# A change to a kernel

A Trainium2 kernel in Tile for eight cores. Each change is traced through the code before it is run; then its result is given, and at the end why.

## The inputs

From the reference program:

~~~python
kernel_name = 'mk_conv_preact_d2_conv_nhwc128_a2a4be'
~~~

The reference program's inputs, by name, type and shape, before any split over the cores:

~~~text
x: bfloat16 [1, 256, 256, 128]
L0_conv_ln_scale: bfloat16 [128]
L0_conv_ln_bias: bfloat16 [128]
L0_conv_Wq: bfloat16 [128, 128]
L0_conv_Wk: bfloat16 [128, 128]
L0_conv_Wv: bfloat16 [128, 128]
L0_conv_Wb: bfloat16 [128, 4]
L0_conv_Wg: bfloat16 [128, 128]
L0_conv_Wo: bfloat16 [128, 128]
L1_conv_w_in: bfloat16 [512, 128]
L1_conv_conv_w: bfloat16 [256, 1, 3, 3]
L1_conv_conv_b: bfloat16 [256]
L1_conv_x_proj_w: bfloat16 [4, 40, 256]
L1_conv_dt_w: bfloat16 [4, 256, 8]
L1_conv_dt_b: bfloat16 [4, 256]
L1_conv_A_logs: bfloat16 [1024, 16]
L1_conv_Ds: bfloat16 [1024]
L1_conv_ln_w: bfloat16 [256]
L1_conv_ln_b: bfloat16 [256]
L1_conv_w_out: bfloat16 [128, 256]
~~~

## The kernel

This version passes the check below. Parts that the changes do not touch are left out, as marked.

~~~python
import concourse.bass as bass
from concourse import mybir
from concourse.masks import make_identity
from concourse.kernels.custom_comms.mesh import (
    tile_mesh_allgather_device,
    tile_mesh_alltoall_device,
)
from contextlib import ExitStack
F32 = mybir.dt.float32
BF = mybir.dt.bfloat16
ACT = mybir.ActivationFunctionType
ALU = mybir.AluOpType
AX = mybir.AxisListType
RG = [list(range(8))]
NPIX = 65536
def input_shard_spec():
    R = ("core_a", "core_b", "hbm")
    return {
        "x": (None, R, None, None),
        "L1_conv_dt_w": (("core_a", "core_b"), "hbm", None),
        "L1_conv_dt_b": (("core_a", "core_b"), "hbm"),
        "L1_conv_A_logs": (R, None),
        "L1_conv_Ds": (R,),
    }
class K:
    pass
def kernel(tc, ins, outs):
    nc = tc.nc
    S = K()
    S.tc, S.nc, S.ins, S.outs = tc, nc, ins, outs
    S.pid = nc.sync.partition_id()
    D = lambda name, shape, dt=BF: nc.dram_tensor(name, shape, dt)
    S.x1loc = D("x1loc", [32, 256, 128])
    S.x1full = D("x1full", [256, 256, 128])
    S.mtab = D("mtab", [1, 9], F32)
    S.zdr = D("zdr", [128, 64, 256])
    S.snd = [D(f"snd{q}", [8, 168, 2048]) for q in range(4)]
    S.rx = [D(f"rx{q}", [8, 168, 2048]) for q in range(4)]
    S.ysend = [D(f"ysend{q}", [8, 128, 2048]) for q in range(4)]
    S.yrecv = [D(f"yrecv{q}", [8, 128, 2048]) for q in range(4)]
    S.ycs = D("ycs", [8, 32, 32, 256])
    S.ycr = D("ycr", [8, 32, 32, 256])
    with ExitStack() as es:
        S.cp = es.enter_context(tc.sbuf_pool(name="consts", bufs=1))
        consts(S)
        with ExitStack() as e2:
            S.xp = e2.enter_context(tc.sbuf_pool(name="xp", bufs=1))
            layer0(S)
            stage3(S)
        scan_stage(S)
        tail(S)
def a2a(S, dst, src, st):
    tile_mesh_alltoall_device(
        S.tc, dst[:, :, :].rearrange("a b c -> (a b c)"), src[:, :, :].rearrange("a b c -> (a b c)"),
        pattern="R (S c) -> S (R c)", replica_groups=RG, stream=f"s{st}")
def consts(S):
    nc, cp, tc, ins = S.nc, S.cp, S.tc, S.ins
    S.ident = cp.tile([128, 128], BF, name="ident")
    make_identity(nc, S.ident[:])
    S.identF = cp.tile([128, 128], F32, name="identF")
    nc.vector.tensor_copy(out=S.identF[:], in_=S.ident[:])
    S.ones = cp.tile([128, 128], BF, name="ones")
    nc.vector.memset(S.ones[:], 1.0)
    mt = cp.tile([1, 9], F32, name="mt")
    nc.vector.memset(mt[:], 1.0)
    nc.vector.memset(mt[:, 0:1], 0.0)
    nc.vector.memset(mt[:, 8:9], 0.0)
    nc.sync.dma_start(out=S.mtab[:, :], in_=mt[:])
    S.hm = cp.tile([128, 2], F32, name="hm")
    nc.sync.dma_start(out=S.hm[:], in_=S.mtab[0, bass.ds(S.pid, 2)].partition_broadcast(128))
    S.Gm = cp.tile([128, 128], F32, name="Gm")
    with tc.sbuf_pool(name="gmt", bufs=1) as p, tc.psum_pool(name="gmp", bufs=1) as pp:
        E = p.tile([32, 128], F32, name="E")
        nc.vector.memset(E[:], 1.0)
        nc.gpsimd.affine_select(out=E[:], in_=E[:], pattern=[[1, 128]], compare_op=ALU.is_ge, fill=0.0, base=0, channel_multiplier=-4)
        nc.gpsimd.affine_select(out=E[:], in_=E[:], pattern=[[-1, 128]], compare_op=ALU.is_ge, fill=0.0, base=3, channel_multiplier=4)
        g = pp.tile([128, 128], F32, name="g")
        nc.tensor.matmul(g[:], lhsT=E[:], rhs=E[:], start=True, stop=True)
        nc.scalar.mul(out=S.Gm[:], in_=g[:], mul=1.0 / (4.0 * NPIX))
def gn_stats(S, xt, R, M, nm):
    nc, tc = S.nc, S.tc
    with tc.sbuf_pool(name="gn" + nm, bufs=1) as p, tc.psum_pool(name="gnp" + nm, bufs=1) as pp:
        gram = pp.tile([128, 128], F32, name="gram")
        sm = pp.tile([128, 1], F32, name="sm")
# ... lines 85 to 87 left out
        st = p.tile([128, 2], F32, name="st")
        nc.vector.tensor_copy(out=st[:, 0:1], in_=sm[:])
        dg = p.tile([128, 128], F32, name="dg")
        nc.vector.tensor_tensor(out=dg[:], in0=gram[:], in1=S.identF[:], op=ALU.mult)
        nc.vector.tensor_reduce(out=st[:, 1:2], in_=dg[:], axis=AX.X, op=ALU.add)
        ev = p.tile([128, 8, 2], F32, name="ev")
        tile_mesh_allgather_device(tc, ev[:], st[:], "R p f -> S p R f", replica_groups=RG)
        tot = p.tile([128, 2], F32, name="tot")
        nc.vector.tensor_reduce(out=tot[:], in_=ev[:].rearrange("p r f -> p f r"), axis=AX.X, op=ALU.add)
        gp = pp.tile([128, 2], F32, name="gp")
        nc.tensor.matmul(gp[:], lhsT=S.Gm[:], rhs=tot[:], start=True, stop=True)
        mv = p.tile([128, 2], F32, name="mv")
        nc.vector.tensor_copy(out=mv[:], in_=gp[:])
        t = p.tile([128, 1], F32, name="t")
# ... lines 102 to 104 left out
        sd = p.tile([128, 1], F32, name="sd")
# ... lines 106 to 109 left out
def layer0(S):
    nc, tc, ins, xp, cp = S.nc, S.tc, S.ins, S.xp, S.cp
    ident = S.ident
    xt = xp.tile([128, 32, 2, 128], BF, name="xt")
# ... lines 114 to 116 left out
        eng = nc.sync if q % 2 == 0 else nc.scalar
        eng.dma_start(out=xtv[:, q * 8:(q + 1) * 8, :], in_=xin[:, q * 8:(q + 1) * 8, :])
    S.xt = xt
    S.x1 = xp.tile([128, 32, 2, 128], BF, name="x1")
    R1 = cp.tile([128, 1], F32, name="R1")
    M1 = cp.tile([128, 1], F32, name="M1")
    xb = xt[:].rearrange("i h p c -> i (h p) c")
    gn_stats(S, xb, R1, M1, "a")
    with ExitStack() as es:
        en = es.enter_context
        L = en(tc.sbuf_pool(name="l0", bufs=1))
        Wq = L.tile([128, 128], BF, name="Wq")
        Wk = L.tile([128, 128], BF, name="Wk")
        Wv = L.tile([128, 128], BF, name="Wv")
        Wg = L.tile([128, 128], BF, name="Wg")
        Wo = L.tile([128, 128], BF, name="Wo")
        Wb = L.tile([128, 4], BF, name="Wb")
        for t, n in ((Wq, "Wq"), (Wk, "Wk"), (Wv, "Wv"), (Wg, "Wg"), (Wo, "Wo"), (Wb, "Wb")):
            nc.gpsimd.dma_start(out=t[:], in_=ins["L0_conv_" + n][:, :])
        lnc = L.tile([128, 2], BF, name="lnc")
        nc.gpsimd.dma_start(out=lnc[:, 0:1], in_=ins["L0_conv_ln_scale"][:].unsqueeze(1))
        nc.gpsimd.dma_start(out=lnc[:, 1:2], in_=ins["L0_conv_ln_bias"][:].unsqueeze(1))
        lnf = L.tile([128, 2], F32, name="lnf")
        nc.vector.tensor_copy(out=lnf[:], in_=lnc[:])
        qT = L.tile([128, 64, 128], BF, name="qT")
        kT = L.tile([128, 64, 128], BF, name="kT")
        v = L.tile([128, 64, 128], BF, name="v")
        gt = L.tile([128, 64, 128], BF, name="gt")
        bia = L.tile([128, 64, 4], BF, name="bia")
        evb = L.tile([128, 8, 32, 2, 4], BF, name="evb")
        bsb = L.tile([128, 4, 2, 2, 128], BF, name="bsb")
        with ExitStack() as e1:
            e1n = e1.enter_context
            P = e1n(tc.sbuf_pool(name="l0n", bufs=1))
            rbc = P.tile([128, 2, 128], BF, name="rbc")
            with tc.psum_pool(name="rbp", bufs=2) as pp:
                for i, col in enumerate((R1, M1)):
                    w = P.tile([128, 128], F32, name="w")
                    nc.vector.tensor_scalar(out=w[:], in0=S.ones[:], scalar1=col[:, 0:1], scalar2=None, op0=ALU.mult)
                    ps = pp.tile([128, 128], F32, name="ps")
                    nc.tensor.matmul(ps[:], lhsT=w[:], rhs=S.identF[:], start=True, stop=True)
                    nc.vector.tensor_copy(out=rbc[:, i, :], in_=ps[:])
            xg = P.tile([128, 64, 128], BF, name="xg")
            sq = P.tile([128, 64, 128], BF, name="sq")
            s12 = P.tile([128, 2, 64], F32, name="s12")
# ... lines 162 to 168 left out
            mean = P.tile([128, 64], F32, name="mean")
            rstd = P.tile([128, 64], F32, name="rstd")
            t = P.tile([128, 64], F32, name="t")
# ... lines 172 to 180 left out
            zT = P.tile([128, 64, 128], BF, name="zT")
            with tc.psum_pool(name="tp", bufs=2) as tp, tc.psum_pool(name="pj", bufs=4) as pj:
                for q in range(8):
                    ps = tp.tile([128, 8, 128], BF, name="ps")
# ... lines 185 to 187 left out
                pb = pj.tile([128, 64, 4], F32, name="pb", bufs=1)
# ... lines 189 to 192 left out
                for q in range(16):
                    sl = slice(q * 4, q * 4 + 4)
                    for wi, (W, dst) in enumerate(((Wq, qT), (Wk, kT))):
                        ps = pj.tile([128, 4, 128], F32, name="pq")
# ... lines 197 to 201 left out
                    for wi, (W, dst) in enumerate(((Wv, v), (Wg, gt))):
                        ps = pj.tile([128, 4, 128], F32, name="pv", tag="pq")
# ... lines 204 to 209 left out
                for f in range(4):
                    ps = tp.tile([128, 2, 2, 128], BF, name="pbT", tag="ps")
                    for pjj in range(2):
                        for kb in range(2):
                            src = evb[:, :, :, kb, f].rearrange("k r (u p) -> k r u p", p=2)[:, :, :, pjj]
                            bt = P.tile([128, 128], BF, name="bt", bufs=3)
# ... lines 216 to 219 left out
        sp = en(tc.psum_pool(name="sp", bufs=2))
# ... lines 221 to 223 left out
        for h in range(32):
            o = op.tile([128, 2, 4, 32], F32, name="o")
            sums = wk.tile([128, 2, 4], F32, name="sums")
            for hp in range(2):
                Sx = sp.tile([128, 2, 2, 256], F32, name="Sx")
# ... lines 229 to 236 left out
                mx = wk.tile([128, 2, 2], F32, name="mx")
                nc.vector.tensor_reduce(out=mx[:], in_=Sx[:], axis=AX.X, op=ALU.max, negate=True)
                Pm = wk.tile([128, 2, 2, 256], BF, name="Pm")
# ... lines 240 to 242 left out
                pt = ptp.tile([128, 2, 2, 2, 128], BF, name="pt")
# ... lines 244 to 247 left out
                PT = wk.tile([128, 2, 2, 2, 128], BF, name="PT")
# ... lines 249 to 254 left out
            rs = wk.tile([128, 2, 4], F32, name="rs")
            nc.vector.reciprocal(out=rs[:], in_=sums[:])
            og = wk.tile([128, 2, 4, 32], BF, name="og")
            nc.vector.tensor_tensor(out=og[:], in0=o[:], in1=rs[:].unsqueeze(3).to_broadcast([128, 2, 4, 32]), op=ALU.mult)
            og2 = wk.tile([128, 2, 128], BF, name="og2")
            nc.gpsimd.tensor_tensor(out=og2[:], in0=og[:].rearrange("j p f d -> j p (f d)"), in1=gt[:, 2 * h:2 * h + 2, :], op=ALU.mult)
            ogp = mp.tile([128, 2, 128], BF, name="ogp", tag="m")
            for pjj in range(2):
                nc.tensor.transpose(ogp[:, pjj, :], og2[:, pjj, :], ident[:])
            ogT = wk.tile([128, 2, 128], BF, name="ogT")
            nc.vector.tensor_copy(out=ogT[:], in_=ogp[:])
            xo = mp.tile([128, 2, 128], F32, name="xo", tag="m")
# ... lines 267 to 275 left out
    S.R2 = cp.tile([128, 1], F32, name="R2")
    S.M2 = cp.tile([128, 1], F32, name="M2")
    gn_stats(S, S.x1[:].rearrange("i h p c -> i (h p) c"), S.R2, S.M2, "b")
def stage3(S):
    nc, tc, ins, cp = S.nc, S.tc, S.ins, S.cp
    ident = S.ident
    pid = S.pid
    with ExitStack() as es:
        en = es.enter_context
        C = en(tc.sbuf_pool(name="s3", bufs=1))
        wt = C.tile([128, 9, 256], BF, name="wt")
        wz = C.tile([128, 256], BF, name="wz")
        xpj = C.tile([128, 2, 2, 104], BF, name="xpj")
        cb = C.tile([128, 2], F32, name="cb")
        with tc.sbuf_pool(name="s3w", bufs=2) as W, tc.psum_pool(name="s3wp", bufs=2) as wp:
            win = W.tile([128, 4, 128], BF, name="win", bufs=1)
            nc.sync.dma_start(out=win[:], in_=ins["L1_conv_w_in"].rearrange("(b d) c -> d b c", d=128))
            cw = W.tile([128, 2, 9], BF, name="cw", bufs=1)
            nc.sync.dma_start(out=cw[:], in_=ins["L1_conv_conv_w"].rearrange("(b d) o y x -> d b (o y x)", d=128))
            cwf = W.tile([128, 2, 9], F32, name="cwf", bufs=1)
            nc.vector.tensor_copy(out=cwf[:], in_=cw[:])
            cbb = W.tile([128, 2], BF, name="cbb", bufs=1)
            nc.sync.dma_start(out=cbb[:], in_=ins["L1_conv_conv_b"].rearrange("(b d) -> d b", d=128))
            nc.vector.tensor_copy(out=cb[:], in_=cbb[:])
            ps = wp.tile([128, 2, 128], BF, name="psz", tag="ps")
# ... lines 301 to 303 left out
            for b in range(2):
                ws = W.tile([128, 9, 128], BF, name="ws")
                for t in range(9):
                    nc.gpsimd.tensor_scalar(out=ws[:, t, :], in0=win[:, b, :], scalar1=cwf[:, b, t:t + 1], scalar2=None, op0=ALU.mult)
                for t0 in (0, 8):
                    n = min(8, 9 - t0)
                    ps = wp.tile([128, 8, 128], BF, name="psw", tag="ps")
# ... lines 311 to 313 left out
            xw = W.tile([40, 4, 256], BF, name="xw", bufs=1)
            nc.sync.dma_start(out=xw[:], in_=ins["L1_conv_x_proj_w"].rearrange("k r d -> r k d"))
            nc.vector.memset(xpj[:], 0.0)
            for k in range(4):
                ps = wp.tile([128, 2, 40], BF, name="psx", tag="ps")
# ... lines 319 to 322 left out
        RM = C.tile([128, 2, 2], F32, name="RM")
# ... lines 324 to 328 left out
        halo = C.tile([128, 2, 2, 128], BF, name="halo")
        nc.sync.dma_start(out=halo[:, 0], in_=S.x1full[bass.ds(lo, 1)].rearrange("o (i p) c -> i (o p) c", p=2))
        nc.sync.dma_start(out=halo[:, 1], in_=S.x1full[bass.ds(hi, 1)].rearrange("o (i p) c -> i (o p) c", p=2))
        xcol = C.tile([128, 2, 34, 128], BF, name="xcol")
# ... lines 333 to 343 left out
        for img in range(2):
            x2T = C.tile([128, 34, 2, 130], BF, name=f"x2T{img}")
            x2.append(x2T)
            nc.vector.memset(x2T[:, :, :, 0:1], 0.0)
            nc.vector.memset(x2T[:, :, :, 129:130], 0.0)
            def blk(r, p):
                if img == 1:
                    return xcol[:, p, r, :]
                if r == 0:
                    return halo[:, 0, p, :]
                if r == 33:
                    return halo[:, 1, p, :]
                return S.x1[:, r - 1, p, :]
            groups = [(0, 1), (33, 1)] + [(1 + 4 * g, 4) for g in (0, 1, 2, 7, 6, 5, 3, 4)]
            for gi, (r0, n) in enumerate(groups):
                ps = tp.tile([128, 4, 2, 128], BF, name="pst")
# ... lines 360 to 372 left out
        for bi, blkq in enumerate((0, 3, 1, 2)):
            for img in range(2):
                x2T = x2[img]
                xcf = [xcp.tile([128, 2, 1024], BF, name=f"xcf{dh}") for dh in range(2)]
                for dh in range(2):
                    for rh in range(2):
                        rg = blkq * 2 + rh
                        for p in range(2):
                            ps = pc.tile([128, 4, 128], F32, name="psc")
                            first = True
                            for a in range(3):
                                for b in (-1, 0, 1):
# ... lines 385 to 387 left out
                                    nc.tensor.matmul(ps[:], lhsT=wt[:, t, dh * 128:dh * 128 + 128], rhs=x2T[:, rg * 4 + a:rg * 4 + a + 4, q, j0:j0 + 128], start=first, stop=(a == 2 and b == 1))
                                    first = False
                            S.silu1 = nc.scalar.activation(out=xcf[dh][:, p, rh * 512:rh * 512 + 512], in_=ps[:].rearrange("d r i -> d (r i)"), func=ACT.Silu, bias=cb[:, dh:dh + 1])
                dbl = xcp.tile([104, 2048], BF, name="dbl")
                flat = [x[:].rearrange("d a b -> d (a b)") for x in xcf]
                for g in range(4):
                    ps = pd.tile([104, 512], F32, name="psd")
# ... lines 395 to 400 left out
                for dh in range(2):
# ... lines 402 to 404 left out
                    xr = xcp.tile([128, 2048], BF, name="xr")
# ... lines 406 to 409 left out
            if bi == 1:
                a2a(S, S.rx[0], S.snd[0], 0)
                a2a(S, S.rx[3], S.snd[3], 3)
                for r in range(0, 32, 4):
                    zt = zp.tile([128, 8, 256], BF, name="zt")
                    for j in range(4):
                        ps = pc.tile([128, 2, 256], F32, name="psz2", tag="psc")
                        for p in range(2):
                            nc.tensor.matmul(ps[:, p, :], lhsT=x2[0][:, r + j + 1, p, 1:129], rhs=wz[:], start=True, stop=True)
                        S.silu2 = nc.scalar.activation(out=zt[:, 2 * j:2 * j + 2, :], in_=ps[:], func=ACT.Silu)
                    nc.sync.dma_start(out=S.zdr[:, 2 * r:2 * r + 8, :], in_=zt[:])
def scan_stage(S):
    nc, tc, ins = S.nc, S.tc, S.ins
    ident, ones = S.ident, S.ones
    T2, T = 2048, 1024
    G = 2
    NCH = 32
    N = NCH * 16
    pid = S.pid
    rev = pid // 4
    ET = mybir.EngineType
    with ExitStack() as es:
        en = es.enter_context
        cc = en(tc.sbuf_pool(name="scc", bufs=1))
        al = cc.tile([128, 16], BF, name="al")
        nc.sync.dma_start(out=al[:], in_=ins["L1_conv_A_logs"][:, :])
        Acol = cc.tile([128, 16], F32, name="Acol")
        dtbb = cc.tile([128, 1], BF, name="dtbb")
        nc.sync.dma_start(out=dtbb[:], in_=ins["L1_conv_dt_b"].rearrange("k d -> d k"))
        dtb = cc.tile([128, 1], F32, name="dtb")
        nc.vector.tensor_copy(out=dtb[:], in_=dtbb[:])
        dtw = cc.tile([8, 128], BF, name="dtw")
        nc.sync.dma_start(out=dtw[:], in_=ins["L1_conv_dt_w"][0].rearrange("d r -> r d"))
        dsb = cc.tile([128, 1], BF, name="dsb")
        nc.sync.dma_start(out=dsb[:], in_=ins["L1_conv_Ds"][:].unsqueeze(1))
        dsf = cc.tile([128, 1], F32, name="dsf")
        nc.vector.tensor_copy(out=dsf[:], in_=dsb[:])
        dD = cc.tile([128, 128], BF, name="dD")
        nc.vector.tensor_scalar(out=dD[:], in0=ident[:], scalar1=dsf[:], scalar2=None, op0=ALU.mult)
        id64 = cc.tile([128, 64], BF, name="id64")
        nc.vector.tensor_tensor(out=id64[:], in0=ident[:, 0:64], in1=ident[:, 64:128], op=ALU.add)
        idr = cc.tile([128, 64, 8], BF, name="idr")
        nc.vector.tensor_copy(out=idr[:], in_=id64[:].unsqueeze(2).to_broadcast([128, 64, 8]))
        Hs = []
        for n in range(16):
            H = cc.tile([128, 2 + T], BF, name=f"H{n}")
            nc.vector.memset(H[:, T + 1:T + 2], 0.0)
            Hs.append(H)
        chp = en(tc.sbuf_pool(name="chp", bufs=2))
        ch1 = en(tc.sbuf_pool(name="ch1", bufs=1))
        rep = en(tc.sbuf_pool(name="rep", bufs=3))
        wk = en(tc.sbuf_pool(name="wk", bufs=3))
        dgp = en(tc.sbuf_pool(name="dgp", bufs=1))
        lps = en(tc.psum_pool(name="lps", bufs=1))
        yps = en(tc.psum_pool(name="yps", bufs=1))
        mps = en(tc.psum_pool(name="mps", bufs=2))
        H2 = [slice(0, 512), slice(512, 1024)]
        PRO = {5: (2,), 6: (3,), 7: (9,), 8: (0,), 10: (5, 10), 11: (6,), 12: (1,), 13: (4,), 14: (7,)}
        DA = [0, 4, 8, 14, 20, 26, 32]
# ... lines 469 to 471 left out
        def chunk_load(c):
            C = chs[c] = Ch()
            s = c // 4
            C.se = rev * (7 - 2 * s) + s
            C.src = S.rx[c % 4][bass.ds(C.se, 1), :, :].rearrange("o r t -> (o r) t")
            C.xt = ch1.tile([128, 2, T], BF, name="xt")
            nc.sync.dma_start(out=C.xt[:], in_=C.src[0:128, :].rearrange("d (p t) -> d p t", p=2))
            sm = ch1.tile([128, T2], BF, name="sm")
            C.dts, C.bc1 = sm[0:8, :], sm[32:48, :].rearrange("n (p t) -> n p t", p=2)
            C.b2, C.cb = sm[64:80, 0:T], sm[64:80, T:T2]
            nc.sync.dma_start(out=C.dts, in_=C.src[128:136, :])
            nc.sync.dma_start(out=C.bc1[:, 0, :], in_=C.src[136:152, 0:T])
            nc.sync.dma_start(out=C.bc1[:, 1, :], in_=C.src[152:168, 0:T])
            for q in range(2):
                nc.sync.dma_start(out=C.b2.rearrange("n (k q t) -> n q k t", k=8, q=2)[:, q], in_=C.src[136:152, T + q * 512:T + q * 512 + 512].rearrange("n (k t) -> n k t", k=8))
            C.rep = {}
        def rep_load(gi):
            if gi >= N // G:
                return
            c, g = divmod(gi, 16 // G)
            C = chs[c]
            br = rep.tile([128, G, T], BF, name="br")
            cr = rep.tile([128, G, 2, T], BF, name="cr")
            nc.sync.dma_start(out=br[:], in_=C.src[136 + g * G:136 + (g + 1) * G, 0:T].partition_broadcast(128))
            nc.sync.dma_start(out=cr[:], in_=C.src[152 + g * G:152 + (g + 1) * G, :].rearrange("n (p t) -> n p t", p=2).partition_broadcast(128))
            C.rep[g] = (br, cr)
        def pro(c, k):
            C = chs[c]
            if k == 0:
                C.dl = chp.tile([128, 2, T], F32, name="dl")
                C.du = chp.tile([128, 2, T], BF, name="du")
                C.ds = chp.tile([128, T], F32, name="ds")
            if k in (0, 8):
                for q in (0, 1) if k == 0 else (2, 3):
                    pre = mps.tile([128, 512], F32, name="pre")
                    nc.tensor.matmul(pre[:], lhsT=dtw[:], rhs=C.dts[:, q * 512:q * 512 + 512], start=True, stop=True)
                    nc.scalar.activation(out=C.dl[:, q // 2, H2[q % 2]], in_=pre[:], func=ACT.Softplus, bias=dtb[:])
            if k == 8:
                C.dlb = ch1.tile([128, 2, T], BF, name="dlb")
# ... lines 511 to 520 left out
            if k == 9:
                C.Bc = chp.tile([128, 8, 16], BF, name="Bc")
                C.Bf = chp.tile([128, 4, 8], F32, name="Bf")
                pB = mps.tile([128, 8, 16], BF, name="pB", tag="pre")
# ... lines 525 to 529 left out
            if k == 4:
                C.duT = chp.tile([128, 8, 128], BF, name="duT")
                pT = mps.tile([128, 8, 128], BF, name="pT", tag="pre")
# ... lines 533 to 536 left out
            if k == 3:
                C.gd = ch1.tile([128, T], BF, name="gd")
                for q in range(2):
                    gp = mps.tile([128, 512], F32, name="gp", tag="pre")
# ... lines 541 to 545 left out
        def act_aa(i):
            if i >= N:
                return
            C, n = chs[i // 16], i % 16
            X = st[i] = Ch()
            X.C, X.n = C, n
            X.aa = wk.tile([128, 2, T], BF, name="aa", bufs=4)
            nc.scalar.activation(out=X.aa[:], in_=C.dl[:], func=ACT.Exp, scale=Acol[:, n:n + 1])
        def act_P(i):
            if i >= N:
                return
            X = st[i]
            X.P = wk.tile([128, T], F32, name="P", bufs=4)
            nc.scalar.activation(out=X.P[:], in_=X.C.ds[:], func=ACT.Exp, scale=Acol[:, X.n:X.n + 1])
        def bm(i):
            if i >= N:
                return
            X = st[i]
            X.br, X.cr = X.C.rep[X.n // G]
            j = X.n % G
            X.b = wk.tile([128, T], BF, name="b")
            nc.vector.tensor_tensor(out=X.b[:], in0=X.C.du[:, 0, :], in1=X.br[:, j], op=ALU.mult)
        def mm(i):
            if i >= N:
                return
            X = st[i]
            X.m = wk.tile([128, T], BF, name="m")
            nc.vector.tensor_tensor(out=X.m[:], in0=X.aa[:, 1, :], in1=X.b[:], op=ALU.mult)
        def diag(c, h, part):
            C = chs[c]
            if part == 0:
                if h == 0:
                    C.dg = []
                C.dg.append(dgp.tile([128, 8, 64, 8], BF, name=f"dg{h}"))
            ks = slice(4 * part, 4 * part + 4)
            nc.vector.tensor_tensor(
                out=C.dg[h][:, ks], in0=idr[:].unsqueeze(1).to_broadcast([128, 4, 64, 8]),
                in1=C.Bc[:, ks, 8 * h:8 * h + 8].unsqueeze(2).to_broadcast([128, 4, 64, 8]), op=ALU.mult)
        def diag_act(c, lo, hi):
            C = chs[c]
            for e in range(lo, hi):
                j, n = divmod(e, 8)
                nc.scalar.activation(out=C.dg[1][:, 4 + j, :, n], in_=id64[:], func=ACT.Copy, scale=C.Bf[:, j, n:n + 1])
        def q1(i):
            if i >= N:
                return
            X = st[i]
            X.q1 = wk.tile([128, T], BF, name="q1")
            nc.gpsimd.tensor_tensor(out=X.q1[:], in0=X.aa[:, 0, :], in1=X.cr[:, X.n % G, 0, :], op=ALU.mult)
        def Lmm(i):
            if i >= N:
                return
            X = st[i]
            X.L = lps.tile([128, T], F32, name="L")
            for j in range(8):
                for q in range(2):
                    pr = slice(64 * q, 64 * q + 64)
                    nc.tensor.matmul(X.L[:, q * 512 + j * 64:q * 512 + j * 64 + 64], lhsT=X.C.duT[pr, j, :], rhs=X.C.dg[X.n // 8][pr, j, :, X.n % 8], start=(j == 0), stop=False)
            for q in range(2):
                nc.tensor.matmul(X.L[:, H2[q]], lhsT=ident[:], rhs=X.m[:, H2[q]], start=False, stop=True)
        def carry_in(i):
            if i >= N:
                return
            X = st[i]
            X.H = Hs[X.n]
            nc.scalar.copy(out=X.H[:, 1:2], in_=X.H[:, T + 1:T + 2])
        def acc_w(i):
            X, C = st[i], st[i].C
            if X.n == 0:
                C.y2 = yps.tile([128, T], F32, name="y2")
                for q in range(2):
                    nc.tensor.matmul(C.y2[:, H2[q]], lhsT=dD[:], rhs=C.xt[:, 1, H2[q]], start=True, stop=False)
            for q in range(2):
                nc.tensor.matmul(C.y2[:, H2[q]], lhsT=ident[:], rhs=X.w[:, H2[q]], start=False, stop=(X.n == 15))
            if X.n == 15:
                C.yo = ch1.tile([128, 2, T], BF, name="yo")
                nc.scalar.copy(out=C.yo[:, 1, :], in_=C.y2[:])
        def acc_v(i):
            X, C = st.pop(i), chs[i // 16]
            if X.n == 0:
                C.y1 = yps.tile([128, T], F32, name="y1")
                for q in range(2):
                    nc.tensor.matmul(C.y1[:, H2[q]], lhsT=ident[:], rhs=C.gd[:, H2[q]], start=True, stop=False)
                    nc.tensor.matmul(C.y1[:, H2[q]], lhsT=dD[:], rhs=C.xt[:, 0, H2[q]], start=False, stop=False)
            for q in range(2):
                nc.tensor.matmul(C.y1[:, H2[q]], lhsT=ident[:], rhs=X.v[:, H2[q]], start=False, stop=(X.n == 15))
            if X.n == 15:
                nc.scalar.copy(out=C.yo[:, 0, :], in_=C.y1[:])
                nc.sync.dma_start(out=S.ysend[(i // 16) % 4][bass.ds(C.se, 1), :, :].rearrange("o d (p t) -> (o d) p t", p=2), in_=C.yo[:])
        with tc.manual_schedule(engines={ET.Activation, ET.DVE, ET.Pool, ET.PE}):
# ... lines 636 to 657 left out
            for i in range(N):
                c, n = divmod(i, 16)
                X = st[i]
                nc.vector.tensor_tensor_scan(out=X.H[:, 2:], data0=X.P[:], data1=X.L[:], initial=X.H[:, 1:2], op0=ALU.mult, op1=ALU.add)
                Lmm(i + 1)
                if n == 9 and c + 1 < NCH:
                    pro(c + 1, 8)
                carry_in(i + 2)
# ... lines 666 to 668 left out
                X.v = wk.tile([128, T], BF, name="v", bufs=4)
                nc.gpsimd.tensor_tensor(out=X.v[:], in0=X.q1[:], in1=X.H[:, 1:1 + T], op=ALU.mult)
                q1(i + 2)
                X.w = wk.tile([128, T], BF, name="w")
# ... lines 673 to 678 left out
                if n < 6:
                    diag_act(c, DA[n], DA[n + 1])
                if n in (13, 14) and c + 1 < NCH:
                    diag(c + 1, 0, n - 13)
                if i > 1:
# ... lines 684 to 686 left out
                if c + 1 < NCH:
                    for k in PRO.get(n, ()):
                        pro(c + 1, k)
                if n == 2 and c + 1 < NCH:
                    chunk_load(c + 1)
                if i == 1:
                    a2a(S, S.rx[2], S.snd[2], 2)
                if n == 4 and c > 28:
                    a2a(S, S.yrecv[c - 29], S.ysend[c - 29], c - 29)
            acc_v(N - 2)
            acc_w(N - 1)
            acc_v(N - 1)
        a2a(S, S.yrecv[3], S.ysend[3], 3)
def tail(S):
    nc, tc, ins = S.nc, S.tc, S.ins
    ident = S.ident
    with ExitStack() as es:
        en = es.enter_context
        C = en(tc.sbuf_pool(name="tc_", bufs=1))
        wo = C.tile([128, 2, 128], BF, name="wo")
        lw = C.tile([128, 2, 256], BF, name="lw")
        nc.gpsimd.dma_start(out=lw[:, 0, :], in_=ins["L1_conv_ln_w"][:].partition_broadcast(128))
        nc.gpsimd.dma_start(out=lw[:, 1, :], in_=ins["L1_conv_ln_b"][:].partition_broadcast(128))
        wr = C.tile([128, 256], BF, name="wr")
        nc.sync.dma_start(out=wr[:], in_=ins["L1_conv_w_out"][:, :])
        with tc.psum_pool(name="twp", bufs=1) as wp:
            ps = wp.tile([128, 2, 128], BF, name="ps")
            for dh in range(2):
                nc.tensor.transpose(ps[:, dh, :], wr[:, dh * 128:dh * 128 + 128], ident[:])
            nc.vector.tensor_copy(out=wo[:], in_=ps[:])
        ypool = en(tc.sbuf_pool(name="yp", bufs=2))
        rpool = en(tc.sbuf_pool(name="rp", bufs=2))
        pp = en(tc.psum_pool(name="tpp", bufs=3))
        p2 = en(tc.psum_pool(name="tp2", bufs=2))
        for c in range(4):
            yf = ypool.tile([128, 2, 2, 8, 128], BF, name="yf")
            yr = ypool.tile([128, 2, 2, 8, 128], BF, name="yr")
            for dh in range(2):
                nc.sync.dma_start(out=yf[:, dh].rearrange("d p r i -> d (p r i)"), in_=S.yrecv[c][2 + dh])
                nc.sync.dma_start(out=yr[:, dh].rearrange("d p r i -> d (p r i)"), in_=S.yrecv[3 - c][6 + dh])
            for dh in range(2):
                fl = yf[:, dh].rearrange("d p r i -> d (p r i)")
                rl = yr[:, dh].rearrange("d p r i -> d (p r i)")
                (nc.gpsimd if dh == 0 else nc.vector).tensor_tensor(out=fl, in0=fl, in1=rl[:, ::-1], op=ALU.add)
            yc = ypool.tile([128, 8, 2, 256], BF, name="yc")
            for r in range(8):
                ps = pp.tile([128, 2, 256], F32, name="psy")
                for p in range(2):
                    for dh in range(2):
                        o = ps[:, p, dh * 128:dh * 128 + 128]
                        nc.tensor.matmul(o, lhsT=yf[:, dh, p, r, :], rhs=ident[:], start=True, stop=True)
                if r % 2 == 0:
                    nc.scalar.copy(out=yc[:, r], in_=ps[:])
                else:
                    nc.vector.tensor_copy(out=yc[:, r], in_=ps[:])
            ycv = S.ycs[:, :, :, :].rearrange("d (i p) w e -> p (d i) w e", p=2)
            for p in range(2):
                last = nc.scalar.dma_start(out=ycv[p][:, c * 8:c * 8 + 8, :], in_=yc[:, :, p, :])
        outv = S.outs[0][0].rearrange("(s q h) w c -> q s h w c", s=8, q=4)
        def row_loads(c, eng):
            yf = ypool.tile([128, 2, 2, 8, 128], BF, name="yf")
            yr = ypool.tile([128, 2, 2, 8, 128], BF, name="yr")
            zt = ypool.tile([128, 8, 2, 256], BF, name="zt")
            x1 = ypool.tile([128, 8, 2, 128], BF, name="x1")
            for dh in range(2):
                eng.dma_start(out=yr[:, dh].rearrange("d p r i -> d (p r i)"), in_=S.yrecv[3 - c][4 + dh])
                eng.dma_start(out=yf[:, dh].rearrange("d p r i -> d (p r i)"), in_=S.yrecv[c][dh])
            eng.dma_start(out=zt[:].rearrange("i h p d -> i (h p) d"), in_=S.zdr[:, c * 16:c * 16 + 16, :])
            eng.dma_start(out=x1[:].rearrange("i h p c -> i h (p c)"), in_=S.x1loc[c * 8:c * 8 + 8].rearrange("h (i p) c -> i h (p c)", p=2))
            return yf, yr, zt, x1
        with tc.manual_schedule(engines={mybir.EngineType.Pool}):
            tile_mesh_alltoall_device(
                tc, S.ycr[:, :, :, :].rearrange("a b c d -> (a b c d)"), S.ycs[:, :, :, :].rearrange("a b c d -> (a b c d)"),
                pattern="R (S c) -> S (R c)", replica_groups=RG, stream="yc")
            first = row_loads(0, nc.gpsimd)
        for c in range(4):
            yf, yr, zt, x1 = first if c == 0 else row_loads(c, nc.scalar)
            for dh in range(2):
                fl = yf[:, dh].rearrange("d p r i -> d (p r i)")
                rl = yr[:, dh].rearrange("d p r i -> d (p r i)")
                (nc.gpsimd if dh == 0 else nc.vector).tensor_tensor(out=fl, in0=fl, in1=rl[:, ::-1], op=ALU.add)
            yc = ypool.tile([128, 8, 2, 256], BF, name="yc")
            for s in range(8):
                nc.sync.dma_start(out=yc[16 * s:16 * s + 16].rearrange("i h p d -> i h (p d)"), in_=S.ycr[s, c * 8:c * 8 + 8].rearrange("h (i p) d -> i h (p d)", p=2))
            ot = ypool.tile([128, 8, 2, 128], BF, name="ot")
            yn = ypool.tile([128, 8, 2, 256], BF, name="yn")
            mv = ypool.tile([128, 16, 2], F32, name="mv")
            rstd = ypool.tile([128, 16], F32, name="rstd")
            ysb = ypool.tile([128, 8, 2, 256], BF, name="ysb")
            for r in range(8):
                ps = pp.tile([128, 2, 256], F32, name="psy")
                for p in range(2):
                    nc.tensor.matmul(ps[:, p, :], lhsT=ident[:], rhs=yc[:, r, p, :], start=True, stop=False)
                    for dh in range(2):
                        o = ps[:, p, dh * 128:dh * 128 + 128]
                        nc.tensor.matmul(o, lhsT=yf[:, dh, p, r, :], rhs=ident[:], start=False, stop=(dh == 1))
                for p in range(2):
                    bs = ypool.tile([128, 6], F32, name="bs")
                    nc.vector.bn_stats(out=bs[:], in_=ps[:, p, :])
                    nc.vector.bn_aggr(out=mv[:, 2 * r + p, :], in_=bs[:])
                nc.scalar.copy(out=ysb[:, r], in_=ps[:])
            tv = ypool.tile([128, 16], F32, name="tv")
            nc.vector.tensor_scalar(out=tv[:], in0=mv[:, :, 1], scalar1=1e-5, scalar2=None, op0=ALU.add)
            nc.scalar.activation(out=tv[:], in_=tv[:], func=ACT.Sqrt)
            nc.vector.reciprocal(out=rstd[:], in_=tv[:])
            for r in range(8):
                for p in range(2):
                    b = 2 * r + p
                    nc.vector.tensor_scalar(out=yn[:, r, p, :], in0=ysb[:, r, p, :], scalar1=mv[:, b, 0:1], scalar2=rstd[:, b:b + 1], op0=ALU.subtract, op1=ALU.mult)
            ynf = yn[:].rearrange("i h p d -> i (h p) d")
            nc.vector.tensor_tensor(out=ynf, in0=ynf, in1=lw[:, 0:1, :].to_broadcast([128, 16, 256]), op=ALU.mult)
            nc.vector.tensor_tensor(out=ynf, in0=ynf, in1=lw[:, 1:2, :].to_broadcast([128, 16, 256]), op=ALU.add)
            nc.vector.tensor_tensor(out=yn[:], in0=yn[:], in1=zt[:], op=ALU.mult)
            for r in range(8):
                pt = p2.tile([128, 2, 2, 128], BF, name="pt")
                for p in range(2):
                    for dh in range(2):
                        nc.tensor.transpose(pt[:, dh, p, :], yn[:, r, p, dh * 128:dh * 128 + 128], ident[:])
                yT = ypool.tile([128, 2, 2, 128], BF, name="yT", bufs=3)
                nc.scalar.copy(out=yT[:], in_=pt[:])
                po = p2.tile([128, 2, 128], F32, name="po")
                for p in range(2):
                    for dh in range(2):
                        nc.tensor.matmul(po[:, p, :], lhsT=yT[:, dh, p, :], rhs=wo[:, dh, :], start=(dh == 0), stop=(dh == 1))
                nc.vector.tensor_tensor(out=ot[:, r], in0=po[:], in1=x1[:, r], op=ALU.add)
            rec = rpool.tile([128, 8, 2048], BF, name="rec")
            tile_mesh_allgather_device(tc, rec[:], ot[:].rearrange("i h p c -> i (h p c)"), "R p f -> S p R f", replica_groups=RG, stream=f"s{c}")
            for s in range(8):
                nc.sync.dma_start(out=outv[c, s].rearrange("h (i p) c -> i h (p c)", p=2), in_=rec[:, s].rearrange("i (h f) -> i h f", h=8))
~~~

## The check

Each version is built for the chip and then run in the instruction-level simulator with its race detector on. The run must end, and the outputs must be finite and agree with the reference within bounds. A version can fail by a data race, a semaphore race, a deadlock, NaN or inf, wrong values, a read of memory that it has not written, or a refusal by the build. The simulator fills memory that was never written with NaN and refuses most reads of bytes that still belong to an earlier tile. Tile gives a tile its slot at its first write; tiles of one tag take their slots in the order in which the code first writes them, while other ready work may be reordered; a deadlock over slots is found when the kernel is built.

## Change 1, to the kernel above

~~~diff
--- before.py
+++ after.py
@@ -38,8 +38,6 @@
     S.rx = [D(f"rx{q}", [8, 168, 2048]) for q in range(4)]
     S.ysend = [D(f"ysend{q}", [8, 128, 2048]) for q in range(4)]
     S.yrecv = [D(f"yrecv{q}", [8, 128, 2048]) for q in range(4)]
-    S.ycs = D("ycs", [8, 32, 32, 256])
-    S.ycr = D("ycr", [8, 32, 32, 256])
     with ExitStack() as es:
         S.cp = es.enter_context(tc.sbuf_pool(name="consts", bufs=1))
         consts(S)
@@ -427,6 +425,7 @@
     N = NCH * 16
     pid = S.pid
     rev = pid // 4
+    kpr = pid // 2 - rev * 2 - (pid + 2) // 8 * 2
     ET = mybir.EngineType
     with ExitStack() as es:
         en = es.enter_context
@@ -464,7 +463,7 @@
         yps = en(tc.psum_pool(name="yps", bufs=1))
         mps = en(tc.psum_pool(name="mps", bufs=2))
         H2 = [slice(0, 512), slice(512, 1024)]
-        PRO = {5: (2,), 6: (3,), 7: (9,), 8: (0,), 10: (5, 10), 11: (6,), 12: (1,), 13: (4,), 14: (7,)}
+        PRO = {5: (2,), 6: (3,), 7: (9,), 8: (0,), 10: (5, 10), 11: (6,), 13: (1, 4), 14: (7,)}
         DA = [0, 4, 8, 14, 20, 26, 32]
         class Ch:
             pass
@@ -618,8 +617,8 @@
             for q in range(2):
                 nc.tensor.matmul(C.y2[:, H2[q]], lhsT=ident[:], rhs=X.w[:, H2[q]], start=False, stop=(X.n == 15))
             if X.n == 15:
-                C.yo = ch1.tile([128, 2, T], BF, name="yo")
-                nc.scalar.copy(out=C.yo[:, 1, :], in_=C.y2[:])
+                C.yo = ch1.tile([128, 8, 2, 8, 16], BF, name="yo")
+                nc.scalar.copy(out=C.yo[:, :, 1], in_=C.y2[:].rearrange("d (r s i) -> d s r i", r=8, s=8))
         def acc_v(i):
             X, C = st.pop(i), chs[i // 16]
             if X.n == 0:
@@ -630,8 +629,14 @@
             for q in range(2):
                 nc.tensor.matmul(C.y1[:, H2[q]], lhsT=ident[:], rhs=X.v[:, H2[q]], start=False, stop=(X.n == 15))
             if X.n == 15:
-                nc.scalar.copy(out=C.yo[:, 0, :], in_=C.y1[:])
-                nc.sync.dma_start(out=S.ysend[(i // 16) % 4][bass.ds(C.se, 1), :, :].rearrange("o d (p t) -> (o d) p t", p=2), in_=C.yo[:])
+                nc.scalar.copy(out=C.yo[:, :, 0], in_=C.y1[:].rearrange("d (r s i) -> d s r i", r=8, s=8))
+                sq, q = divmod(i // 16, 4)
+                yv = S.ysend[q][:, :, :].rearrange("a d (b t) -> (a d b t)", b=8).rearrange("(a d t) -> a d t", d=128, t=256)
+                for sp in range(8):
+                    slot = nc.s_assert_within(
+                        rev * (63 - 16 * sq - 2 * sp) + kpr * (7 * (sp - sq)) + (8 * sq + sp), 0, 63,
+                        skip_runtime_bounds_check_because="for every rank the slot is 8 * a + b with a and b in range(8)")
+                    nc.sync.dma_start(out=yv[bass.ds(slot, 1)].rearrange("o d t -> (o d) t"), in_=C.yo[:, sp].rearrange("d p r i -> d (p r i)"))
         with tc.manual_schedule(engines={ET.Activation, ET.DVE, ET.Pool, ET.PE}):
             nc.scalar.activation(out=Acol[:], in_=al[:], func=ACT.Exp)
             nc.vector.tensor_scalar(out=Acol[:], in0=Acol[:], scalar1=-1.0, scalar2=None, op0=ALU.mult)
@@ -715,76 +720,51 @@
                 nc.tensor.transpose(ps[:, dh, :], wr[:, dh * 128:dh * 128 + 128], ident[:])
             nc.vector.tensor_copy(out=wo[:], in_=ps[:])
         ypool = en(tc.sbuf_pool(name="yp", bufs=2))
-        rpool = en(tc.sbuf_pool(name="rp", bufs=2))
         pp = en(tc.psum_pool(name="tpp", bufs=3))
         p2 = en(tc.psum_pool(name="tp2", bufs=2))
-        for c in range(4):
-            yf = ypool.tile([128, 2, 2, 8, 128], BF, name="yf")
-            yr = ypool.tile([128, 2, 2, 8, 128], BF, name="yr")
-            for dh in range(2):
-                nc.sync.dma_start(out=yf[:, dh].rearrange("d p r i -> d (p r i)"), in_=S.yrecv[c][2 + dh])
-                nc.sync.dma_start(out=yr[:, dh].rearrange("d p r i -> d (p r i)"), in_=S.yrecv[3 - c][6 + dh])
-            for dh in range(2):
-                fl = yf[:, dh].rearrange("d p r i -> d (p r i)")
-                rl = yr[:, dh].rearrange("d p r i -> d (p r i)")
-                (nc.gpsimd if dh == 0 else nc.vector).tensor_tensor(out=fl, in0=fl, in1=rl[:, ::-1], op=ALU.add)
-            yc = ypool.tile([128, 8, 2, 256], BF, name="yc")
-            for r in range(8):
-                ps = pp.tile([128, 2, 256], F32, name="psy")
-                for p in range(2):
-                    for dh in range(2):
-                        o = ps[:, p, dh * 128:dh * 128 + 128]
-                        nc.tensor.matmul(o, lhsT=yf[:, dh, p, r, :], rhs=ident[:], start=True, stop=True)
-                if r % 2 == 0:
-                    nc.scalar.copy(out=yc[:, r], in_=ps[:])
-                else:
-                    nc.vector.tensor_copy(out=yc[:, r], in_=ps[:])
-            ycv = S.ycs[:, :, :, :].rearrange("d (i p) w e -> p (d i) w e", p=2)
-            for p in range(2):
-                last = nc.scalar.dma_start(out=ycv[p][:, c * 8:c * 8 + 8, :], in_=yc[:, :, p, :])
-        outv = S.outs[0][0].rearrange("(s q h) w c -> q s h w c", s=8, q=4)
-        def row_loads(c, eng):
-            yf = ypool.tile([128, 2, 2, 8, 128], BF, name="yf")
-            yr = ypool.tile([128, 2, 2, 8, 128], BF, name="yr")
+        outv = S.outs[0][0].rearrange("(s q h) w c -> q s h w c", s=8, q=8)
+        FL = "d h s p r i -> d (h s) (p r i)"
+        def src(q, k):
+            return S.yrecv[q][2 * k:2 * k + 2].rearrange("h d (s t) -> (h d s t)", s=8).rearrange("(s d t) -> d s t", d=128, t=256)
+        colF = C.tile([128, 4, 2, 8, 2, 8, 16], BF, name="colF")
+        colR = C.tile([128, 4, 2, 8, 2, 8, 16], BF, name="colR")
+        def col_load(q):
+            nc.sync.dma_start(out=colF[:, q].rearrange(FL), in_=src(q, 1))
+            nc.sync.dma_start(out=colR[:, 3 - q].rearrange(FL), in_=src(q, 3))
+        def row_loads(c):
+            rF = ypool.tile([128, 2, 8, 2, 8, 16], BF, name="rF")
+            rR = ypool.tile([128, 2, 8, 2, 8, 16], BF, name="rR")
             zt = ypool.tile([128, 8, 2, 256], BF, name="zt")
             x1 = ypool.tile([128, 8, 2, 128], BF, name="x1")
-            for dh in range(2):
-                eng.dma_start(out=yr[:, dh].rearrange("d p r i -> d (p r i)"), in_=S.yrecv[3 - c][4 + dh])
-                eng.dma_start(out=yf[:, dh].rearrange("d p r i -> d (p r i)"), in_=S.yrecv[c][dh])
-            eng.dma_start(out=zt[:].rearrange("i h p d -> i (h p) d"), in_=S.zdr[:, c * 16:c * 16 + 16, :])
-            eng.dma_start(out=x1[:].rearrange("i h p c -> i h (p c)"), in_=S.x1loc[c * 8:c * 8 + 8].rearrange("h (i p) c -> i h (p c)", p=2))
-            return yf, yr, zt, x1
-        with tc.manual_schedule(engines={mybir.EngineType.Pool}):
-            tile_mesh_alltoall_device(
-                tc, S.ycr[:, :, :, :].rearrange("a b c d -> (a b c d)"), S.ycs[:, :, :, :].rearrange("a b c d -> (a b c d)"),
-                pattern="R (S c) -> S (R c)", replica_groups=RG, stream="yc")
-            first = row_loads(0, nc.gpsimd)
+            nc.sync.dma_start(out=rF[:].rearrange(FL), in_=src(c, 0))
+            nc.sync.dma_start(out=rR[:].rearrange(FL), in_=src(3 - c, 2))
+            nc.scalar.dma_start(out=zt[:].rearrange("i h p d -> i (h p) d"), in_=S.zdr[:, c * 16:c * 16 + 16, :])
+            nc.scalar.dma_start(out=x1[:].rearrange("i h p c -> i h (p c)"), in_=S.x1loc[c * 8:c * 8 + 8].rearrange("h (i p) c -> i h (p c)", p=2))
+            return rF, rR, zt, x1
+        for q in range(4):
+            col_load(q)
         for c in range(4):
-            yf, yr, zt, x1 = first if c == 0 else row_loads(c, nc.scalar)
-            for dh in range(2):
-                fl = yf[:, dh].rearrange("d p r i -> d (p r i)")
-                rl = yr[:, dh].rearrange("d p r i -> d (p r i)")
-                (nc.gpsimd if dh == 0 else nc.vector).tensor_tensor(out=fl, in0=fl, in1=rl[:, ::-1], op=ALU.add)
-            yc = ypool.tile([128, 8, 2, 256], BF, name="yc")
-            for s in range(8):
-                nc.sync.dma_start(out=yc[16 * s:16 * s + 16].rearrange("i h p d -> i h (p d)"), in_=S.ycr[s, c * 8:c * 8 + 8].rearrange("h (i p) d -> i h (p d)", p=2))
+            rF, rR, zt, x1 = row_loads(c)
             ot = ypool.tile([128, 8, 2, 128], BF, name="ot")
             yn = ypool.tile([128, 8, 2, 256], BF, name="yn")
             mv = ypool.tile([128, 16, 2], F32, name="mv")
             rstd = ypool.tile([128, 16], F32, name="rstd")
-            ysb = ypool.tile([128, 8, 2, 256], BF, name="ysb")
             for r in range(8):
                 ps = pp.tile([128, 2, 256], F32, name="psy")
+                i = 4 * c + r // 2
+                pr = r % 2
                 for p in range(2):
-                    nc.tensor.matmul(ps[:, p, :], lhsT=ident[:], rhs=yc[:, r, p, :], start=True, stop=False)
                     for dh in range(2):
                         o = ps[:, p, dh * 128:dh * 128 + 128]
-                        nc.tensor.matmul(o, lhsT=yf[:, dh, p, r, :], rhs=ident[:], start=False, stop=(dh == 1))
+                        nc.tensor.matmul(o, lhsT=rF[:, dh, :, p, r, :], rhs=ident[:], start=True, stop=False)
+                        nc.tensor.matmul(o, lhsT=rR[:, dh, :, 1 - p, 7 - r, ::-1], rhs=ident[:], start=False, stop=False)
+                        nc.tensor.matmul(o, lhsT=colF[:, :, dh, :, pr, p::2, i].rearrange("d q s r -> d s q r"), rhs=ident[:], start=False, stop=False)
+                        nc.tensor.matmul(o, lhsT=colR[:, :, dh, :, 1 - pr, 7 - p::-2, 15 - i].rearrange("d q s r -> d s q r"), rhs=ident[:], start=False, stop=True)
                 for p in range(2):
                     bs = ypool.tile([128, 6], F32, name="bs")
                     nc.vector.bn_stats(out=bs[:], in_=ps[:, p, :])
                     nc.vector.bn_aggr(out=mv[:, 2 * r + p, :], in_=bs[:])
-                nc.scalar.copy(out=ysb[:, r], in_=ps[:])
+                nc.scalar.copy(out=yn[:, r], in_=ps[:])
             tv = ypool.tile([128, 16], F32, name="tv")
             nc.vector.tensor_scalar(out=tv[:], in0=mv[:, :, 1], scalar1=1e-5, scalar2=None, op0=ALU.add)
             nc.scalar.activation(out=tv[:], in_=tv[:], func=ACT.Sqrt)
@@ -792,24 +772,26 @@
             for r in range(8):
                 for p in range(2):
                     b = 2 * r + p
-                    nc.vector.tensor_scalar(out=yn[:, r, p, :], in0=ysb[:, r, p, :], scalar1=mv[:, b, 0:1], scalar2=rstd[:, b:b + 1], op0=ALU.subtract, op1=ALU.mult)
+                    nc.vector.tensor_scalar(out=yn[:, r, p, :], in0=yn[:, r, p, :], scalar1=mv[:, b, 0:1], scalar2=rstd[:, b:b + 1], op0=ALU.subtract, op1=ALU.mult)
             ynf = yn[:].rearrange("i h p d -> i (h p) d")
             nc.vector.tensor_tensor(out=ynf, in0=ynf, in1=lw[:, 0:1, :].to_broadcast([128, 16, 256]), op=ALU.mult)
             nc.vector.tensor_tensor(out=ynf, in0=ynf, in1=lw[:, 1:2, :].to_broadcast([128, 16, 256]), op=ALU.add)
             nc.vector.tensor_tensor(out=yn[:], in0=yn[:], in1=zt[:], op=ALU.mult)
-            for r in range(8):
-                pt = p2.tile([128, 2, 2, 128], BF, name="pt")
-                for p in range(2):
-                    for dh in range(2):
-                        nc.tensor.transpose(pt[:, dh, p, :], yn[:, r, p, dh * 128:dh * 128 + 128], ident[:])
-                yT = ypool.tile([128, 2, 2, 128], BF, name="yT", bufs=3)
-                nc.scalar.copy(out=yT[:], in_=pt[:])
-                po = p2.tile([128, 2, 128], F32, name="po")
-                for p in range(2):
-                    for dh in range(2):
-                        nc.tensor.matmul(po[:, p, :], lhsT=yT[:, dh, p, :], rhs=wo[:, dh, :], start=(dh == 0), stop=(dh == 1))
-                nc.vector.tensor_tensor(out=ot[:, r], in0=po[:], in1=x1[:, r], op=ALU.add)
-            rec = rpool.tile([128, 8, 2048], BF, name="rec")
-            tile_mesh_allgather_device(tc, rec[:], ot[:].rearrange("i h p c -> i (h p c)"), "R p f -> S p R f", replica_groups=RG, stream=f"s{c}")
-            for s in range(8):
-                nc.sync.dma_start(out=outv[c, s].rearrange("h (i p) c -> i h (p c)", p=2), in_=rec[:, s].rearrange("i (h f) -> i h f", h=8))
+            for h in range(2):
+                for r in range(4 * h, 4 * h + 4):
+                    pt = p2.tile([128, 2, 2, 128], BF, name="pt")
+                    for p in range(2):
+                        for dh in range(2):
+                            nc.tensor.transpose(pt[:, dh, p, :], yn[:, r, p, dh * 128:dh * 128 + 128], ident[:])
+                    yT = ypool.tile([128, 2, 2, 128], BF, name="yT", bufs=3)
+                    nc.scalar.copy(out=yT[:], in_=pt[:])
+                    po = p2.tile([128, 2, 128], F32, name="po")
+                    for p in range(2):
+                        for dh in range(2):
+                            nc.tensor.matmul(po[:, p, :], lhsT=yT[:, dh, p, :], rhs=wo[:, dh, :], start=(dh == 0), stop=(dh == 1))
+                    nc.vector.tensor_tensor(out=ot[:, r], in0=po[:], in1=x1[:, r], op=ALU.add)
+                rec = ypool.tile([128, 8, 1024], BF, name="rec")
+                u = 2 * c + h
+                tile_mesh_allgather_device(tc, rec[:], ot[:, 4 * h:4 * h + 4].rearrange("i h p c -> i (h p c)"), "R p f -> S p R f", replica_groups=RG, stream=f"s{u % 4}")
+                for s in range(8):
+                    nc.sync.dma_start(out=outv[u, s].rearrange("h (i p) c -> i h (p c)", p=2), in_=rec[:, s].rearrange("i (h f) -> i h f", h=4))
~~~

### Trace

1. Hunks in order.
   - `ycs`/`ycr` are dropped from DRAM.
   - `kpr` is added in scan_stage.
   - In `PRO`, step 1 moves from n=12 to n=13, ahead of step 4.
   - `yo` becomes [128,8,2,8,16], and both copies into it permute.
   - One `ysend` DMA per chunk becomes eight, at a register-held `slot`.
   - The tail loses the column loop, the "yc" all-to-all and the Pool manual schedule. It gains `colF`/`colR`, `rF`/`rR` and four matmuls per PSUM region.
   - `ysb` merges into `yn`.
   - The output gather is split in two; `rec` becomes [128,8,1024] in `ypool`, on stream `s{u % 4}`.

2. `kpr = pid // 2 - rev * 2 - (pid + 2) // 8 * 2`. For pid 0,1 it gives 0; for 2,3 it gives 1; for 4,5 it gives 2-2-0=0; for 6,7 it gives 3-2-2=-1. With `rev` = 0,0,1,1 these four pairs are k=0 to 3.

3. Slot values.
   - k=0: 8sq+sp.
   - k=1: adding 7(sp-sq) gives 8sp+sq.
   - k=2: 63-16sq-2sp+8sq+sp = 63-8sq-sp, so a=7-sq and b=7-sp.
   - k=3: subtracting 7(sp-sq) gives 63-8sp-sq, so a=7-sp and b=7-sq.
   - First trip, sq=sp=0: 0, 0, 63, 63. Middle, sq=3, sp=5: 29, 43, 34, 20. Last, 7 and 7: 63, 63, 0, 0.
   - All values stay in 0..63, and for each rank the 64 pairs fill 64 distinct slots. No DMA leaves the tensor, and no byte of `ysend` stays unwritten.

4. Is the slot's geometry right? `yv` flattens 8·128·2048 elements into 64 blocks of 128·256, so eight blocks form one all-to-all destination of 262144 elements. `src(q, k)` flattens two source blocks into 16 blocks (h s) and reads them as d, 16, 256. The destination view `FL` gives [128,16,256]. Writer and reader agree, and h is dh because ranks 2k and 2k+1 are the two halves.

5. `yo` copies: y2 is [128,1024] with t = 128r+16s+i; "d (r s i) -> d s r i" has shape [128,8,8,16], the same as `C.yo[:, :, 1]`. The `p=0` copy in acc_v matches. Bytes remain 4096 per partition. Scalar reads PSUM and writes SBUF, both allowed. Each of the eight DMAs reads a contiguous 256-element run written by both copies.

6. Could chunk c+1 overwrite `yo` while the eight DMAs read it? `ch1` has one buffer, and Tile makes the new tile's first write wait for every accessor of the old one. The DMAs need only copies already placed before them, so no cycle forms.

7. Is `ysend[q]` complete before its all-to-all? ysend[0] last comes from chunk 28. The lines that place its acc calls are partly left out; under `if i > 1:` the final `acc_v(N - 2)` after the loop points to a lag of two, so acc_v for chunk 28 falls at chunk 29, n=1. The trigger is `if n == 4 and c > 28`. The last one follows `acc_v(N - 1)`. Order holds through Tile's tracking of `ysend`.

8. `PRO`: step 1 now runs at n=13, just before step 4, so the pair keeps its order. The body of step 1 and the lookahead of bm/mm are left out. Step 4 makes `duT`, first needed by `Lmm(i + 1)` at n=15. `diag(c+1, 0, 0)` at n=13 needs Bc from step 9 at n=7. No printed consumer of step 1's result falls between the old and new places; the hidden ones stay open as a residual risk.

9. Row matmuls. `rF[:, dh, :, p, r, :]` is 8×16=128 columns in order (s,i), the column pair index. For the reverse scan the removed code flipped (p r i) wholly. The new read has 1-p, 7-r and i reversed within 16, while block reversal is done by b=7-sp. With `src(3 - c, 2)` this equals the old values.

10. Column matmuls. The image row in the shard is 8c+r = 2i+pr, with `i = 4 * c + r // 2` and `pr = r % 2`: c=0, r=0 gives 0,0; c=2, r=5 gives 10,1, row 21 = 16+5; c=3, r=7 gives 15,1, row 31. The column is 32s+8q+2rr+p, so partition 16s+4q+rr matches "d s q r" with `p::2`. In colR, `7 - p::-2` gives 7,5,3,1 or 6,4,2,0, the mirror of 2rr+p; 1-pr and 15-i mirror the row. `colR[:, 3 - q]` mirrors the quarter. Values agree.

11. Are these operands legal? Partition is dim 0, followed by at most three free dims (8,4,4). Steps are 256, 4096 and 32 or -32 elements, all within 16 bits; the Trainium skill's SBUF page describes operands as a 4-D layout with step/count pairs. All are bf16, with 128 contraction rows and 128 output columns.

12. PSUM: `psy` is 2·256·4 = 2048 B, one bank. Does a second `start=True` harm an open group? Under the skill's PSUM page it clears the bank's bits, but in code order each region finishes its four matmuls first, and a finished region keeps its data. Two TensorE instructions on one bank keep queue order in Tile, and matmuls complete in order, so the groups do not interleave. Banks: 3+2+2=7 of 8.

13. Space per partition: colF and colR 65536; two buffers of rF, rR, zt, yn (32768), x1, ot (8192) and rec (16384) make 114688; yT 3072; wo, lw, wr 2048; small tiles and consts a few KiB. About 185 KiB against 208 KiB.

14. `yn` in place: copy, then tensor_scalar on identical input and output elements. bn_stats still reads `ps`. Every yn element is written by the r loop first.

15. Output: `u = 2 * c + h`, and 8·8·4=256 rows, row 32s+4u. The 4·2·128=1024 payload matches `rec`, and "i (h f)" with h=4 gives f=256. The second half writes ot[:,4:8], disjoint from the gather in flight. Streams s0 to s3 are reused in sequence; reuse of `rec` at u+2 rests on the collective's ready signals, which peers wait for.

16. The removed waits belonged to ycs/ycr, which no printed line still names. Col loads wait on `yrecv`, whose writer is the all-to-all.

17. Forecast: no fault follows. The riskiest new access is the register-indexed write to `yv`, closed by step 3 and the bounds 0..63. Residual doubts are the builder's handling of 256 slot expressions and the hidden body of step 1. The version should pass.

Verdict before the run: it passes the check (chance of passing: 78 in 100).

### Result

The version was refused by the build.

~~~text
AssertionError: matmul: the stationary operand (lhsT) lowers to [[4096, 128], [256, 8], [1, 16]], which must be a [K, M] pattern with exactly one free dimension (got 3 dims including the partition dim); slice or rearrange lhsT so its free dims merge (the compiler back end: "RHS AP can only have one free dimension")
~~~

## Trying a fix

The message refuses a matmul whose `lhsT` keeps more than one free dimension. Its pattern is `rF[:, dh, :, p, r, :]`: a partition of `rF` holds 2·8·2·8·16 = 4096 elements, s steps 2·8·16 = 256, and i steps 1 over 16. Since 16 is not 256, s and i cannot merge. The change set this off by storing pixels in blocks of 16 and reading them as a stationary operand; the removed `yf[:, dh, p, r, :]` was one run of 128. The `rR`, `colF` and `colR` operands have the same slip. A repair must supply 128 contiguous pixels per operand. Elementwise adds can walk several free dims, so they gather each pair into `ys`; regrouping by DMA would need two-byte runs for the columns. The exchange layout and direct column reads stay.

~~~diff
--- before.py
+++ after.py
@@ -754,11 +754,20 @@
                 i = 4 * c + r // 2
                 pr = r % 2
+                ys = ypool.tile([128, 2, 2, 2, 128], BF, name="ys")
+                cf = colF[:, :, :, :, pr, :, i].rearrange("d q h s (r p) -> d p (h s) q r", p=2)
+                cr = colR[:, :, :, :, 1 - pr, :, 15 - i].rearrange("d q h s (r p) -> d p (h s) q r", p=2)
+                for p in range(2):
+                    nc.gpsimd.tensor_tensor(
+                        out=ys[:, 0, p].rearrange("d h (s i) -> d (h s) i", i=16),
+                        in0=rF[:, :, :, p, r, :].rearrange("d h s i -> d (h s) i"),
+                        in1=rR[:, :, :, 1 - p, 7 - r, :].rearrange("d h s i -> d (h s) i")[:, :, ::-1], op=ALU.add)
+                    nc.vector.tensor_tensor(
+                        out=ys[:, 1, p].rearrange("d h (s q r) -> d (h s) q r", q=4, r=4),
+                        in0=cf[:, p], in1=cr[:, 1 - p, :, :, ::-1], op=ALU.add)
                 for p in range(2):
                     for dh in range(2):
                         o = ps[:, p, dh * 128:dh * 128 + 128]
-                        nc.tensor.matmul(o, lhsT=rF[:, dh, :, p, r, :], rhs=ident[:], start=True, stop=False)
-                        nc.tensor.matmul(o, lhsT=rR[:, dh, :, 1 - p, 7 - r, ::-1], rhs=ident[:], start=False, stop=False)
-                        nc.tensor.matmul(o, lhsT=colF[:, :, dh, :, pr, p::2, i].rearrange("d q s r -> d s q r"), rhs=ident[:], start=False, stop=False)
-                        nc.tensor.matmul(o, lhsT=colR[:, :, dh, :, 1 - pr, 7 - p::-2, 15 - i].rearrange("d q s r -> d s q r"), rhs=ident[:], start=False, stop=True)
+                        nc.tensor.matmul(o, lhsT=ys[:, 0, p, dh, :], rhs=ident[:], start=True, stop=False)
+                        nc.tensor.matmul(o, lhsT=ys[:, 1, p, dh, :], rhs=ident[:], start=False, stop=True)
                 for p in range(2):
                     bs = ypool.tile([128, 6], F32, name="bs")
~~~

Each `lhsT` is now 128 adjacent elements. Since 8·256 = 2048, dh and s merge, leaving at most three free dims in the adds. Forward row 2r+p meets reverse row 2(3-r)+1-p, which is 7-p-2r. `ys` takes 2 KiB per buffer, 4 KiB in all, inside the estimated margin. The two bf16 pair sums match rounding that the earlier kernel had. The risk is a second fault behind the build refusal: the split gathers and index mapping have not run. Chance of passing: 74 in 100.

The patched version passed the check.

The patched version passed the check, though it was not run on a chip. The run confirms the gathered `ys` operands, the slot mapping and the split gathers together, none of them alone. The patch cures the fault for the check. It gives up summing each forward and reverse pair in PSUM: vector and Pool adds return, rounding pair sums to bf16, and two matmuls per region replace four. No other printed `lhsT` shows the slip. The try's sentence that a repair must supply 128 contiguous pixels per operand is stricter than the message, which asks for exactly one free dimension and sets no step for it; adjacent pixels are one way to have that.

## Why change 1 failed

Outside the DoubleRow modes, the builder lets a stationary operand of a matmul keep exactly one free dimension, after adjacent dimensions have been merged. The rule comes from the message, which quotes the compiler back end. The passing kernel met it because its tail received the 128 pixels of one parity of an image row, or of a column, as one run and did the reversal and the pairing in elementwise adds, before any matmul read the data.

On a chip. The build refuses this version, so no program exists and nothing reaches a chip.

The trace in hindsight. Step 11 went wrong. It asked whether the operands are legal, listed "at most three free dims (8,4,4)", and closed on the 4-D operand layout of the SBUF page. That general form was taken as permission for the stationary side of a matmul, without testing whether the free dims merge into one. The stationary operands that the passing tail prints, such as `yf[:, dh, p, r, :]` and `yT[:, dh, p, :]`, each hold a single run, which was the sign to look for.

Step 17 inherits the error: it placed the main risk in the register-indexed write to `yv`, while the risk lay in the matmul operands. Steps 9 and 10 check values only, which cannot settle legality; their mapping is the one that the patched version keeps, and it passed. The doubts left open in steps 8 and 17, the hidden body of step 1 and the 256 slot expressions, brought no fault in that run.

To carry over. When a change feeds matmul's `lhsT` from a strided or permuted view, write out its step/count pairs and, outside the DoubleRow modes, check that all free dims merge into one; a general limit on operand dims does not settle the stationary side.
